# A change to a kernel

A Trainium2 kernel in raw Bass. Each change is traced through the code before it is run; then its result is given, and at the end why.

## The inputs

The reference program's inputs, by name, type and shape:

~~~text
x: float32 [64, 256, 256]
ctx_1024: float32 [64, 120, 256]
L0_xattn_Wq: float32 [256, 256]
L0_xattn_bq: float32 [256]
L0_xattn_Wk: float32 [256, 256]
L0_xattn_bk: float32 [256]
L0_xattn_Wv: float32 [256, 256]
L0_xattn_bv: float32 [256]
L0_xattn_Wo: float32 [256, 256]
L0_xattn_bo: float32 [256]
L0_xattn_ln_gamma: float32 [256]
L0_xattn_ln_beta: float32 [256]
L1_xattn_enc_in_w: float32 [768, 256]
L1_xattn_enc_in_b: float32 [768]
L1_xattn_enc_out_w: float32 [256, 256]
L1_xattn_enc_out_b: float32 [256]
L1_xattn_enc_ff1_w: float32 [1024, 256]
L1_xattn_enc_ff1_b: float32 [1024]
L1_xattn_enc_ff2_w: float32 [256, 1024]
L1_xattn_enc_ff2_b: float32 [256]
L1_xattn_enc_n1_s: float32 [256]
L1_xattn_enc_n1_b: float32 [256]
L1_xattn_enc_n2_s: float32 [256]
L1_xattn_enc_n2_b: float32 [256]
L1_xattn_enc_rel: float32 [256, 16]
L1_xattn_dec_sa_in_w: float32 [768, 256]
L1_xattn_dec_sa_in_b: float32 [768]
L1_xattn_dec_sa_out_w: float32 [256, 256]
L1_xattn_dec_sa_out_b: float32 [256]
L1_xattn_dec_ca_in_w: float32 [768, 256]
L1_xattn_dec_ca_in_b: float32 [768]
L1_xattn_dec_ca_out_w: float32 [256, 256]
L1_xattn_dec_ca_out_b: float32 [256]
L1_xattn_dec_ff1_w: float32 [1024, 256]
L1_xattn_dec_ff1_b: float32 [1024]
L1_xattn_dec_ff2_w: float32 [256, 1024]
L1_xattn_dec_ff2_b: float32 [256]
L1_xattn_dec_n1_s: float32 [256]
L1_xattn_dec_n1_b: float32 [256]
L1_xattn_dec_n2_s: float32 [256]
L1_xattn_dec_n2_b: float32 [256]
L1_xattn_dec_n3_s: float32 [256]
L1_xattn_dec_n3_b: float32 [256]
L1_xattn_dec_rel_self: float32 [256, 16]
L1_xattn_dec_rel_cross: float32 [256, 16]
~~~

## The kernel

This version passes the check below. Parts that the changes do not touch are left out, as marked.

~~~python
from contextlib import ExitStack
import concourse.bass as bass
from concourse import mybir
F32 = mybir.dt.float32
BF16 = mybir.dt.bfloat16
ALU = mybir.AluOpType
ACT = mybir.ActivationFunctionType
AX = mybir.AxisListType
NB, LQ, D = 64, 256, 256
LK = 120
H, HD = 16, 16
DFF = 1024
P = 128
KC = D // P
TQ = LQ // P
FC = DFF // P
SCALE = 1.0 / HD ** 0.5
MASKED = -1.0e30
EPS_L0, EPS_L1 = 1e-5, 1e-6
ENC, XA, SA, CA = range(4)
COLS = ["enc_bq", "enc_bk", "xa_bq", "xa_bk", "sa_bq", "sa_bk", "ca_bq", "ca_bk",
        "enc_n1_s", "enc_n1_b", "enc_n2_s", "enc_n2_b",
        "dec_n1_s", "dec_n1_b", "dec_n2_s", "dec_n2_b", "dec_n3_s", "dec_n3_b"]
COL = {name: KC * i for i, name in enumerate(COLS)}
COL["enc_ff1"] = KC * len(COLS)
COL["dec_ff1"] = COL["enc_ff1"] + FC
NCOL = COL["dec_ff1"] + FC
ROWS = ["enc_bv", "enc_bo", "enc_ff2", "xa_bv", "xa_bo", "gamma", "beta", "sa_bv", "sa_bo", "ca_bv", "ca_bo", "dec_ff2"]
ROW = {name: i for i, name in enumerate(ROWS)}
PRE = ["enc", "xa", "sa", "ca"]
LINE = 384
def queries(a):
    return LK if a == ENC else LQ
def key_tile(a):
    return P if a == SA else LK
def keys(a):
    return LQ if a == SA else LK
def query_tiles(a):
    return 1 if a == ENC else TQ
def chain_of(a):
    return "A" if a in (ENC, XA) else "B"
def units(a):
    if a == ENC:
        return [(g, 0, 4, 0, 0, LK) for g in range(4)]
    return [x for g in range(4) for x in [(g, 0, 2, 0, 0, LQ), (g, 2, 2, 0, 0, LQ)]
            + [(g, 0, 4, 1, P, LQ - P)] * (a == SA)]
def max_tiles(a):
    if a == ENC:
        return [(0, g, 0, 4, LK) for g in range(4)]
    if a != SA:
        return [(t, g, 0, 4, LK) for t in range(TQ) for g in range(4)]
    return ([(0, g, 0, 4, P) for g in range(4)]
            + [(1, 2 * c + r, v, 2, 2 * P) for c in range(2) for v in (0, 2) for r in range(2)])
def prepare(a, kinds):
    return [(k, a) for k in kinds] + [("mx", a, i) for i in range(len(max_tiles(a)))]
def softmax(a):
    n, out = len(units(a)) // 4, [("mt", a)]
    for u in range(4 * n):
        out.append(("st", a, u))
        if u and u % n == 0:
            out.append(("pv", a, u // n - 1))
    return out + [("pv", a, 3)] + [("tq", a, t) for t in range(query_tiles(a))] + [("tc", a), ("o", a)]
CHAIN_A = ([("ct",), ("ln", "E1"), ("xt",), ("et", ENC)] + prepare(ENC, "qkv") + softmax(ENC) + [("ln", "E2")]
           + [("et", "ff")] + prepare(XA, "qkv") + [("f1", "A", 0), ("f1", "A", 1)] + softmax(XA)[:4]
           + [("f2", "A")] + softmax(XA)[4:] + [("ln", "L0"), ("mem",)])
CHAIN_B = ([("affine",), ("ln", "D1"), ("yt", SA)] + prepare(SA, "qkv") + softmax(SA) + [("ln", "D2")]
           + [("k", CA), ("v", CA), ("yt", CA)] + prepare(CA, "q") + softmax(CA) + [("ln", "D3"), ("yt", "ff")]
           + [("f1", "B", j) for j in range(4)] + [("f2", "B")])
def weight(s):
    k = s[0]
    a = s[1] if len(s) > 1 else None
    enc = a in (ENC, "A")
    return {"ct": .6, "xt": 1.2, "et": 2, "yt": 2.5, "mem": 1, "ln": 5, "affine": 2, "q": 1.2 if enc else 2.4,
            "k": 2.5 if enc else 3, "v": .8 if enc else 1.8, "mx": .7, "mt": 2.5, "st": 1.2, "pv": 1.0 if enc else 1.4,
            "tq": 1.2, "tc": 2, "o": 1.5 if enc else 2.5, "f1": 1.8, "f2": 3}[k]
def merge(a, b):
    out, i, j, ta, tb = [], 0, 0, 0.0, 0.0
    wa, wb = sum(map(weight, a)), sum(map(weight, b))
    while i < len(a) or j < len(b):
        if j == len(b) or (i < len(a) and ta / wa < tb / wb):
            out.append(a[i])
            ta += weight(a[i])
            i += 1
        else:
            out.append(b[j])
            tb += weight(b[j])
            j += 1
    return out
ORDER = merge(CHAIN_A, CHAIN_B)
CHAIN = {s: "A" for s in CHAIN_A} | {s: "B" for s in CHAIN_B}
GENERAL = {"ct": "act", "xt": "act", "et": "act", "yt": "act", "mem": "act", "q": "act", "k": "dve", "v": "dve",
           "mt": "act", "tq": "dve", "tc": "act", "o": "dve", "f1": "act", "f2": "dve"}
NBANK = {"gp": 2, "mx": 2, "st": 2, "ot": 2}
def ring(kinds):
    return [s for s in ORDER if s[0] in kinds]
RINGS = {"gp": ring(GENERAL), "mx": ring(["mx"]), "st": ring(["st"]), "ot": ring(["pv"])}
RING_OF = {s: r for r, xs in RINGS.items() for s in xs}
MR = 64 + 8
SLOTS = {"A": 3, "B": 5}
UNITS = {c: [s for s in ORDER if s[0] == "st" and CHAIN[s] == c] for c in "AB"}
assert all(len(UNITS[c]) % SLOTS[c] == 0 for c in "AB")
def before(step, ring_name, size, phase):
    xs = RINGS[ring_name]
    at = xs.index(step)
    for i in range(at - 1, -1, -1):
        if i % size == at % size and CHAIN[xs[i]] in phase:
            return xs[i], True
    was = {"A": "", "AB": "AB", "B": "AB"}[phase]
    for i in range(len(xs) - 1, -1, -1):
        if i % size == at % size and CHAIN[xs[i]] in was:
            return xs[i], False
    return None, False
def unit_slot(a, u):
    c = chain_of(a)
    return 3 * (c == "B") + UNITS[c].index(("st", a, u)) % SLOTS[c]
def value_step(a, u):
    return ("pv", a, 4 * u // len(units(a)))
for c in "AB":
    for was, s in zip(UNITS[c], UNITS[c][SLOTS[c]:]):
# ... lines 120 to 122 left out
def build(nc, x, ctxt, wm, wff1, wff2, cols, rows, rel_up, rel_down, out):
    with ExitStack() as stack:
        def sb(name, shape, dt=F32):
            return stack.enter_context(nc.sbuf_tensor(name, shape, dt))
        def ps(name, shape):
            return stack.enter_context(nc.psum_tensor(name, shape, F32))
        def sem(name):
            return stack.enter_context(nc.semaphore(name))
        w_sb = sb("w_sb", [P, 16, KC, D])
# ... lines 132 to 134 left out
        row_sb = sb("row_sb", [P, len(ROWS), D])
        ident = sb("ident", [P, P])
        identb = sb("identb", [P, P], BF16)
        head_mask = sb("head_mask", [P, 4])
        pick = sb("pick", [P, 8, P], BF16)
        exponent = sb("exponent", [P, TQ])
        tk = {ENC: sb("tk_enc", [P, H, LK]), SA: sb("tk_sa", [P, H, LQ]), CA: sb("tk_ca", [P, H, LQ])}
        tq = {ENC: sb("tq_enc", [P, H, LK], BF16), SA: sb("tq_sa", [P, H, LQ], BF16), CA: sb("tq_ca", [P, H, LQ], BF16)}
        X = sb("X", [P, TQ, D])
        C = sb("C", [P, 1, D])
        CT = sb("CT", [P, KC, LK])
        ET = sb("ET", [P, KC, LK])
        XT = sb("XT", [P, KC, LQ])
        MEMT = sb("MEMT", [P, KC, LK])
        Y = sb("Y", [P, TQ, D])
        YT = sb("YT", [P, KC, LQ])
        XN = {c: sb("XN" + c, [P, TQ, D]) for c in "AB"}
        CN = XN
        QT = {c: sb("QT" + c, [P, KC, LQ]) for c in "AB"}
        XE = QT["A"][:, 0:1, :]
        QR = {c: sb("QR" + c, [P, KC, LQ], BF16) for c in "AB"}
        KM = {c: sb("KM" + c, [P, KC, 4, w]) for c, w in (("A", LK), ("B", LQ))}
        KR = {c: sb("KR" + c, [P, KC, 4, w], BF16) for c, w in (("A", LK), ("B", LQ))}
        V = {c: sb("V" + c, [P, n, H, HD + 1]) for c, n in (("A", 1), ("B", 2))}
        OC = {c: sb("OC" + c, [P, 4, LQ]) for c in "AB"}
        NM = {c: sb("NM" + c, [P, TQ, MR]) for c in "AB"}
        MT = {c: sb("MT" + c, [P, LQ], BF16) for c in "AB"}
        HID = {"A": OC["A"][:].rearrange("p g n -> p (g n)")[:, 0:FC * LK].rearrange("p (m n) -> p m n", m=FC),
               "B": KM["B"][:].rearrange("p c v n -> p (c v) n")}
        PR = sb("PR", [P, sum(SLOTS.values()), 512])
# ... lines 165 to 169 left out
        PS = {"gp": ps("GP", [P, 2, 512]), "mx": ps("MX", [P, 2, 512]), "st": ps("ST", [P, 2, 512]),
              "ot": ps("OT", [P, 2, 512])}
        lines = nc.dram_tensor("lines", [6, H, LINE], F32, kind="Internal").ap()
        def signal(name, labels):
            return {"sem": sem(name), "at": {x: i + 1 for i, x in enumerate(labels)}, "n": len(labels)}
        def of(chain, kinds, engine=None):
            return [s for s in {"A": CHAIN_A, "B": CHAIN_B}[chain]
                    if s[0] in kinds and (engine is None or GENERAL[s[0]] == engine)]
        LN = {"A": ["E1", "E2", "L0"], "B": ["D1", "D2", "D3"]}
        ln_tiles = {l: 1 if l[0] == "E" else TQ for c in "AB" for l in LN[c]}
        ln_labels = {c: [(l, t) for l in LN[c] for t in range(ln_tiles[l])] for c in "AB"}
        pre_labels = {"A": ["enc_bo", "xa_bo", "enc_ff2"], "B": ["sa_bo", "ca_bo", "dec_ff2"]}
        biased = {c: [s for s in of(c, ["st"]) if s[1] != XA] for c in "AB"}
        full = {c: signal("full" + c, of(c, list(GENERAL) + ["mx", "st", "pv"])) for c in "AB"}
        act_done = {c: signal("act_done" + c, of(c, GENERAL, "act")) for c in "AB"}
        dve_done = {c: signal("dve_done" + c, of(c, GENERAL, "dve")) for c in "AB"}
        mx_done = {c: signal("mx_done" + c, of(c, ["mx"])) for c in "AB"}
        st_biased = {c: signal("st_biased" + c, biased[c]) for c in "AB"}
        p_ready = {c: signal("p_ready" + c, of(c, ["st"])) for c in "AB"}
        oc_ready = {c: signal("oc_ready" + c, of(c, ["pv"])) for c in "AB"}
        den_ready = {c: signal("den_ready" + c, of(c, ["tq"])) for c in "AB"}
        qr_ready = {c: signal("qr_ready" + c, of(c, ["q"])) for c in "AB"}
        kr_ready = {c: signal("kr_ready" + c, of(c, ["k"])) for c in "AB"}
        stats = {c: signal("stats" + c, ln_labels[c]) for c in "AB"}
        aggr = {c: signal("aggr" + c, ln_labels[c]) for c in "AB"}
        eps_added = {c: signal("eps_added" + c, LN[c]) for c in "AB"}
        rstd_ready = {c: signal("rstd_ready" + c, LN[c]) for c in "AB"}
        xn_ready = {c: signal("xn_ready" + c, ln_labels[c]) for c in "AB"}
        pre_added = {c: signal("pre_added" + c, pre_labels[c]) for c in "AB"}
        affine = signal("affine", ["gamma", "beta"])
        chain_of_signal = {id(v[c]): c for v in (full, act_done, dve_done, mx_done, st_biased, p_ready, oc_ready,
                                                 den_ready, qr_ready, kr_ready, stats, aggr, eps_added, rstd_ready,
                                                 xn_ready, pre_added) for c in "AB"}
        chain_of_signal[id(affine)] = "B"
        c_loaded, x_loaded, stored = ({"sem": sem(n), "at": {n: 16}, "n": 16} for n in ("c_loaded", "x_loaded", "stored"))
        chain_of_signal |= {id(c_loaded): "A", id(x_loaded): "A", id(stored): "B"}
        credited = {
            "vector": [dve_done["B"], mx_done["B"], st_biased["B"], den_ready["B"], stats["B"], aggr["B"], xn_ready["B"],
                       affine],
            "scalar": [act_done["B"], p_ready["B"], oc_ready["B"]],
            "tensor": [full["B"]],
            "gpsimd": [qr_ready["B"], kr_ready["B"], eps_added["B"], rstd_ready["B"], pre_added["B"]],
            "sync": [stored],
        }
        w_loaded, built, lines_out, toep = sem("w_loaded"), sem("built"), sem("lines_out"), sem("toep")
        made, ident_made, flip_made = sem("made"), sem("ident_made"), sem("flip_made")
        flip_full, flip_out, zeroed = sem("flip_full"), sem("flip_out"), sem("zeroed")
        settled = {nc.vector: sem("dve_settled"), nc.gpsimd: sem("pool_settled"), nc.sync: sem("sp_settled")}
        block = stack.enter_context(nc.Block())
        def wait(eng, sig, label, it, now=True):
            c = chain_of_signal[id(sig)]
            if isinstance(it, int):
                if it == -1 and (c == "B" or not now):
                    return
                assert not (it == NB - 1 and c == "A" and now)
            eng.wait_ge(sig["sem"], it * sig["n"] + (sig["n"] if now else 0) + sig["at"][label])
        def wait_place(eng, step, it, phase):
            r = RING_OF[step]
            was, same = before(step, r, NBANK[r], phase)
            if was is None:
                return
            c = CHAIN[was]
            if r == "gp":
                sig = (act_done if GENERAL[was[0]] == "act" else dve_done)[c]
            elif r == "mx":
                sig = mx_done[c]
            elif r == "ot":
# ... lines 237 to 240 left out
        def bank(step):
            r = RING_OF[step]
            return PS[r][:, RINGS[r].index(step) % NBANK[r], :]
        def passes(eng, body):
            body(-1, "A")
            with eng.Fori(0, NB - 1) as it:
                body(it, "AB")
            body(NB - 1, "B")
        def steps(phase):
            return [s for s in ORDER if CHAIN[s] in phase]
        def settle(eng):
            eng.sem_inc(settled[eng], 1)
        def col(name, c):
            return col_sb[:, COL[name] + c:COL[name] + c + 1]
        REL = [ENC, SA, CA]
        prw = PR[:].rearrange("p s n -> p (s n)")
        rel_sb = prw[0:H, 0:3 * 512].rearrange("h (r d e) -> h r d e", r=3, d=2)
        stage_big = w_stage = KM["B"][:].rearrange("p c v n -> p (c v n)")
        homes = [b[0:H].rearrange("h c n -> h (c n)")[:, 0:LINE] for b in (XN["A"], XN["B"], QT["A"], QT["B"], XT, YT)]
        tables = []
        for a in REL:
            w = LK if a == ENC else LQ
            tables += [(tk[a], w, 0), (tq[a], w, P if a == ENC else 0)]
        flip = Y[:, 0, 0:P]
        HB = 8
        def block_heads(w):
            return 4 if w == LK else 2
        N_FLIP = sum(H // block_heads(w) for _, w, _ in tables)
        def line(i):
            return homes[i]
        @block.sync
        def _(sp):
            sp.dma_start(w_sb[:].rearrange("p m c n -> p m (c n)"), wm).then_inc(w_loaded, 16)
            sp.dma_start(ff1_sb[:].rearrange("p m c n -> p m (c n)"), wff1).then_inc(w_loaded, 16)
            sp.dma_start(ff2_sb[:].rearrange("p m c n -> p m (c n)"), wff2).then_inc(w_loaded, 16)
            sp.dma_start(col_sb[:], cols).then_inc(w_loaded, 16)
            sp.dma_start(row_sb[:].rearrange("p r d -> p (r d)"),
                         bass.AP(rows.tensor, 0, [[0, P], [1, len(ROWS) * D]])).then_inc(w_loaded, 16)
            for r in range(3):
                sp.dma_start(rel_sb[:, r, 0, :], rel_up[r]).then_inc(toep, 16)
                sp.dma_start(rel_sb[:, r, 1, :], rel_down[r]).then_inc(toep, 16)
            sp.wait_ge(built, 6)
            for i in range(6):
                sp.dma_start(lines[i], line(i)).then_inc(lines_out, 16)
            sp.wait_ge(lines_out, 96)
            done = 0
            for j, (tab, w, off) in enumerate(tables):
                for h0 in range(0, H, HB):
                    if done:
                        sp.wait_ge(flip_out, done)
                    sp.dma_start(stage_big[:, 0:HB * w].rearrange("p (h w) -> p h w", h=HB),
                                 bass.AP(lines.tensor, j * H * LINE + h0 * LINE + off,
                                         [[1, P], [LINE, HB], [1, w]])).then_inc(toep, 16)
                    done += HB // block_heads(w)
            for s in credited["sync"]:
                sp.sem_inc(s["sem"], s["n"])
            def body(it, phase):
                if "A" in phase:
                    wait(sp, full["A"], ("mem",), it, False)
                    settle(sp)
                    nb = it + 1
                    sp.dma_start(C[0:LK, :, :], ctxt[bass.ds(nb, 1)].rearrange("b k d -> k b d")).then_inc(c_loaded["sem"], 16)
                    wait(sp, xn_ready["A"], ("L0", TQ - 1), it, False)
                    settle(sp)
                    sp.dma_start(X[:], x[bass.ds(nb, 1)].rearrange("b (t p) d -> p (b t) d", p=P)).then_inc(x_loaded["sem"], 16)
                if "B" in phase:
                    wait(sp, dve_done["B"], ("f2", "B"), it)
                    settle(sp)
                    sp.dma_start(out[bass.ds(it, 1)].rearrange("b (t p) d -> p (b t) d", p=P), Y[:]).then_inc(stored["sem"], 16)
            passes(sp, body)
            wait(sp, stored, "stored", NB - 1)
        @block.tensor
        def _(pe):
            mm, tr = nc.tensor.matmul, nc.tensor.transpose
            pe.wait_ge(w_loaded, 80)
            pe.wait_ge(ident_made, 4)
            pe.wait_ge(made, 4)
            pe.wait_ge(zeroed, 7)
            pe.wait_ge(flip_made, 2)
            n_block = n_load = 0
            for tab, w, _ in tables:
                nh = block_heads(w)
                for h0 in range(0, H, HB):
                    n_load += 1
                    pe.wait_ge(toep, 16 * (6 + n_load))
                    for q in range(HB // nh):
# ... lines 327 to 329 left out
                        mm(PS["gp"][:, n_block % 2, 0:nh * w], flip, stage_big[:, nh * w * q:nh * w * (q + 1)],
                           start=True, stop=True).then_inc(flip_full, 1)
            pe.wait_ge(flip_out, N_FLIP)
            for s in credited["tensor"]:
                pe.sem_inc(s["sem"], s["n"])
            def transposes(b_, src, nt, n_tiles):
                for c in range(KC):
                    for t in range(n_tiles):
                        at = nt * (n_tiles * c + t)
                        i = tr(b_[:, at:at + nt], src[0:nt, t, P * c:P * (c + 1)], ident[0:nt, 0:nt])
                return i
            def project(b_, w, src, n):
                for c in range(KC):
                    for k in range(KC):
                        i = mm(b_[:, n * c:n * (c + 1)], w[:, k, P * c:P * (c + 1)], src[:, k, 0:n],
                               start=k == 0, stop=k == KC - 1)
                return i
            def project_tokens(b_, w, src, nt, n_tiles, n_k=KC):
                for t in range(n_tiles):
                    for k in range(n_k):
                        i = mm(b_[0:nt, D * t:D * (t + 1)], src[:, k, nt * t:nt * (t + 1)], w[:, k, :],
                               start=k == 0, stop=k == n_k - 1)
                return i
            def body(it, phase):
                for s in steps(phase):
# ... lines 355 to 376 left out
                    elif kind == "k":
                        if a == CA:
                            wait(pe, act_done["A"], ("mem",), it, False)
                        else:
                            wait(pe, act_done[ch], {ENC: ("et", ENC), XA: ("ct",), SA: ("yt", SA)}[a], it)
                    elif kind == "mx" and s[2] == 0:
                        wait(pe, qr_ready[ch], ("q", a), it)
                        wait(pe, kr_ready[ch], ("k", a), it)
                    elif kind == "mt":
                        wait(pe, mx_done[ch], ("mx", a, len(max_tiles(a)) - 1), it)
                    elif kind == "st" and s[2] == 0:
                        wait(pe, act_done[ch], ("mt", a), it)
                    elif kind == "pv":
                        wait(pe, p_ready[ch], ("st", a, len(units(a)) * (s[2] + 1) // 4 - 1), it)
# ... lines 391 to 417 left out
                    elif kind == "mx":
                        t, g, v, nh, n_keys = max_tiles(a)[s[2]]
                        c, r = divmod(g, 2)
                        half = slice(64 * r, 64 * r + 64)
                        o = b_[0:nt, 0:nh * n_keys].rearrange("p (h k) -> p h k", h=nh)
                        if a != XA:
                            h0, j0 = 4 * g + v, 0 if a == ENC else P - P * t
                            mm(o, identb[0:nt, 0:nt], tq[a][0:nt, h0:h0 + nh, j0:j0 + n_keys], start=True, stop=False)
                        i = mm(o, QR[ch][half, c, P * t:P * t + nt], KR[ch][half, c, v:v + nh, 0:n_keys],
                               start=a == XA, stop=True)
                    elif kind == "mt":
                        for t in range(query_tiles(a)):
                            i = tr(b_[0:MR, P * t:P * t + nt], NM[ch][0:nt, t, :], ident[0:nt, 0:nt])
                    elif kind == "st":
                        g, v0, nh, kt, q0, nq = units(a)[s[2]]
                        c, r = divmod(g, 2)
                        half = slice(64 * r, 64 * r + 64)
                        for j in range(nh):
                            o = b_[0:nk, nq * j:nq * (j + 1)]
                            mm(o, pick[half, 4 * c + v0 + j, 0:nk], MT[ch][half, q0:q0 + nq], start=True, stop=False)
                            i = mm(o, KM[ch][half, c, v0 + j, P * kt:P * kt + nk], QT[ch][half, c, q0:q0 + nq],
                                   start=False, stop=True)
                    elif kind == "pv":
                        us = [(u, x) for u, x in enumerate(units(a)) if x[0] == s[2]]
# ... lines 442 to 467 left out
                    i.then_inc(full[ch]["sem"], 1)
            passes(pe, body)
        @block.scalar
        def _(act):
            copy = nc.scalar.copy
            n_block = 0
            for tab, w, _ in tables:
                nh = block_heads(w)
                for q in range(H // nh):
                    n_block += 1
                    act.wait_ge(flip_full, n_block)
                    copy(tab[:, nh * q:nh * (q + 1), :],
                         PS["gp"][:, n_block % 2, 0:nh * w].rearrange("p (h w) -> p h w", h=nh)).then_inc(flip_out, 1)
            act.wait_ge(w_loaded, 80)
            for s in credited["scalar"]:
                act.sem_inc(s["sem"], s["n"])
            def affine_features(b_, dst, scale, bias):
                n = dst.shape[2]
                for c in range(KC):
                    i = nc.scalar.activation(dst[:, c, :], b_[:, n * c:n * (c + 1)], ACT.Identity, bias=col(bias, c),
                                             scale=1.0 if scale is None else col(scale, c))
                return i
            def body(it, phase):
                for s in steps(phase):
                    kind, ch = s[0], CHAIN[s]
                    a = s[1] if len(s) > 1 else None
                    if kind == "st":
                        g, v0, nh, kt, q0, nq = units(a)[s[2]]
                        dst = PR[0:key_tile(a), unit_slot(a, s[2]), 0:nh * nq]
                        src = dst
                        if a == XA:
                            wait(act, full[ch], s, it)
                            src = bank(s)[0:LK, 0:nh * nq]
                        else:
                            wait(act, st_biased[ch], s, it)
                        nc.scalar.activation(dst, src, ACT.Exp).then_inc(p_ready[ch]["sem"], 1)
                        continue
                    if kind == "pv":
                        wait(act, full[ch], s, it)
                        nq = queries(a)
                        copy(OC[ch][:, s[2], 0:nq], bank(s)[:, 0:nq]).then_inc(oc_ready[ch]["sem"], 1)
                        continue
                    if GENERAL.get(kind) != "act":
                        continue
                    b_ = bank(s)
                    wait(act, full[ch], s, it)
                    if kind in ("ct", "xt", "mem", "tc"):
                        dst = {"ct": CT, "xt": XT, "mem": MEMT}.get(kind) or (ET if a == ENC else XT if a == XA else YT)
                        n = dst.shape[2]
                        if kind == "mem":
                            wait(act, full["B"], ("v", CA), it)
                        i = copy(dst[:].rearrange("p c n -> p (c n)"), b_[:, 0:KC * n])
                    elif kind == "et":
                        n = "1" if a == ENC else "2"
                        i = affine_features(b_, ET[:], f"enc_n{n}_s", f"enc_n{n}_b")
                    elif kind == "yt":
                        n = {SA: "1", CA: "2", "ff": "3"}[a]
                        i = affine_features(b_, YT[:], f"dec_n{n}_s", f"dec_n{n}_b")
                    elif kind == "q":
                        i = affine_features(b_, QT[ch][:, :, 0:queries(a)], None, PRE[a] + "_bq")
                    elif kind == "mt":
                        nq = queries(a)
                        i = copy(MT[ch][0:MR, 0:nq], b_[0:MR, 0:nq])
                    elif kind == "f1":
                        n, per = (LK, FC // 2) if ch == "A" else (LQ, FC // 4)
                        for m in range(per):
                            mi = per * s[2] + m
                            i = nc.scalar.activation(HID[ch][:, mi, :], b_[:, n * m:n * (m + 1)], ACT.Relu,
                                                     bias=col("enc_ff1" if ch == "A" else "dec_ff1", mi), scale=1.0)
                    i.then_inc(act_done[ch]["sem"], 1)
            passes(act, body)
        @block.vector
        def _(dve):
            tt, ts, cp = nc.vector.tensor_tensor, nc.vector.tensor_scalar, nc.vector.tensor_copy
            for c in "AB":
                nc.vector.memset(NM[c][:], 0.0).then_inc(zeroed, 1)
                nc.vector.memset(V[c][:], 1.0).then_inc(zeroed, 1)
                nc.vector.memset(MT[c][:], 0.0).then_inc(zeroed, 1)
            nc.vector.memset(PS["ot"][:], 0.0).then_inc(zeroed, 1)
            dve.wait_ge(toep, 96)
            for r in range(3):
                up, down = rel_sb[:, r, 0, :], rel_sb[:, r, 1, :]
# ... lines 550 to 563 left out
                else:
                    nc.vector.memset(lq_[:, LINE - 1:LINE], 0.0)
                    cp(lq_[:, 2 * P - 1:LINE - 1], up[:, P:2 * P]).then_inc(built, 1)
            dve.wait_ge(ident_made, 3)
            cp(identb[:], ident[:]).then_inc(ident_made, 1)
            dve.wait_ge(ident_made, 4)
            cp(pick[0:64], identb[0:64, 0:8].rearrange("p (i o) -> p i o", o=1).broadcast_to([64, 8, P])).then_inc(made, 1)
            cp(pick[64:P], identb[64:P, 64:72].rearrange("p (i o) -> p i o", o=1).broadcast_to([64, 8, P])).then_inc(made, 1)
            nc.vector.tensor_reduce(head_mask[:], ident[:].rearrange("p (r v d) -> p v r d", r=2, v=4), AX.XY,
                                    ALU.add).then_inc(made, 1)
            dve.wait_ge(made, 3)
            ts(head_mask[:], head_mask[:], SCALE, None, ALU.mult).then_inc(made, 1)
            dve.wait_ge(made, 4)
            dve.wait_ge(w_loaded, 80)
            dve.wait_ge(flip_out, N_FLIP)
            dve.wait_ge(zeroed, 7)
            for s in credited["vector"]:
                dve.sem_inc(s["sem"], s["n"])
            def normalise(l, ch, it):
                src, dst, np_ = {"E": (C, XE, LK), "L": (X, XN["A"], P), "D": (Y, XN["B"], P)}[l[0]]
                source = {"E1": (c_loaded, "c_loaded"), "E2": (dve_done["A"], ("o", ENC)), "L0": (dve_done["A"], ("o", XA)),
                          "D1": (affine, "beta"), "D2": (dve_done["B"], ("o", SA)), "D3": (dve_done["B"], ("o", CA))}[l]
                wait(dve, *source, it)
                for t in range(ln_tiles[l]):
                    nc.vector.bn_stats(st6[ch][0:np_, t, :], src[0:np_, t, :]).then_inc(stats[ch]["sem"], 1)
                wait(dve, stats[ch], (l, ln_tiles[l] - 1), it)
                settle(dve)
                for t in range(ln_tiles[l]):
                    nc.vector.bn_aggr(mv[ch][0:np_, t, :], st6[ch][0:np_, t, :]).then_inc(aggr[ch]["sem"], 1)
                wait(dve, rstd_ready[ch], l, it)
                for t in range(ln_tiles[l]):
                    ts(dst[0:np_, t, :], src[0:np_, t, :], mv[ch][0:np_, t, 0:1], rstd[ch][0:np_, t:t + 1],
                       ALU.subtract, ALU.mult).then_inc(xn_ready[ch]["sem"], 1)
            def body(it, phase):
                for s in steps(phase):
# ... lines 599 to 605 left out
                        tt(Y[:], XN["A"][:], gam, ALU.mult).then_inc(affine["sem"], 1)
                        wait(dve, affine, "gamma", it)
                        tt(Y[:], Y[:], bet, ALU.add).then_inc(affine["sem"], 1)
# ... lines 609 to 617 left out
                                                AX.X, ALU.max, negate=True).then_inc(mx_done[ch]["sem"], 1)
                    elif kind == "st" and a != XA:
                        g, v0, nh, kt, q0, nq = units(a)[s[2]]
                        nk, h0 = key_tile(a), 4 * g + v0
                        wait(dve, full[ch], s, it)
                        tt(PR[0:nk, unit_slot(a, s[2]), 0:nh * nq].rearrange("p (h q) -> p h q", h=nh),
                           bank(s)[0:nk, 0:nh * nq].rearrange("p (h q) -> p h q", h=nh),
                           tk[a][0:nk, h0:h0 + nh, 0:nq], ALU.add).then_inc(st_biased[ch]["sem"], 1)
                    elif GENERAL.get(kind) == "dve":
                        b_ = bank(s)
                        wait(dve, full[ch], s, it)
                        if kind == "k":
                            w = keys(a)
                            for c in range(KC):
                                for v in range(4):
                                    i = ts(KM[ch][:, c, v, 0:w], b_[:, w * c:w * (c + 1)], col(PRE[a] + "_bk", c),
                                           head_mask[:, v:v + 1], ALU.add, ALU.mult)
                        elif kind == "v":
                            nk = key_tile(a)
                            bv = row_sb[0:nk, ROW[PRE[a] + "_bv"], :].rearrange("p (h d) -> p h d", h=H)
                            for t in range(keys(a) // nk):
                                i = tt(V[ch][0:nk, t, :, 0:HD], b_[0:nk, D * t:D * (t + 1)].rearrange("p (h d) -> p h d", h=H),
                                       bv, ALU.add)
                        elif kind == "tq":
                            nt = LK if a == ENC else P
                            tqs = of(ch, ["tq"])
# ... lines 644 to 653 left out
                            nc.vector.reciprocal(rd, o[:, :, HD:HD + 1]).then_inc(den_ready[ch]["sem"], 1)
# ... lines 655 to 663 left out
                        i.then_inc(dve_done[ch]["sem"], 1)
            passes(dve, body)
        @block.gpsimd
        def _(pool):
            nc.gpsimd.memset(ident[:], 0.0).then_inc(ident_made, 1)
            pool.wait_ge(ident_made, 1)
            nc.gpsimd.affine_select(out=ident[:], in_=ident[:], compare_op=ALU.not_equal, fill=1.0, base=0,
                                    pattern=[[-1, P]], channel_multiplier=1).then_inc(ident_made, 1)
            nc.gpsimd.memset(exponent[:], -0.5).then_inc(ident_made, 1)
            nc.gpsimd.memset(flip, 0.0).then_inc(flip_made, 1)
            pool.wait_ge(flip_made, 1)
            nc.gpsimd.affine_select(out=flip, in_=flip, compare_op=ALU.not_equal, fill=1.0, base=1 - P,
                                    pattern=[[1, P]], channel_multiplier=1).then_inc(flip_made, 1)
            pool.wait_ge(ident_made, 3)
            pool.wait_ge(w_loaded, 80)
            for s in credited["gpsimd"]:
                pool.sem_inc(s["sem"], s["n"])
            def inverse_deviation(l, ch, it):
                n_t, np_ = ln_tiles[l], LK if l[0] == "E" else P
                eps = EPS_L0 if l == "L0" else EPS_L1
                wait(pool, aggr[ch], (l, n_t - 1), it)
                settle(pool)
                nc.gpsimd.tensor_scalar(ve[ch][0:np_, 0:n_t], mv[ch][0:np_, 0:n_t, 1], eps, 1.0, ALU.add,
                                        ALU.mult).then_inc(eps_added[ch]["sem"], 1)
                wait(pool, eps_added[ch], l, it)
                nc.gpsimd.tensor_tensor(rstd[ch][0:np_, 0:n_t], ve[ch][0:np_, 0:n_t], exponent[0:np_, 0:n_t],
                                        ALU.pow).then_inc(rstd_ready[ch]["sem"], 1)
            def add_row(name, dst, ch):
                np_, n_t, _ = dst.shape
                r = row_sb[0:np_, ROW[name]:ROW[name] + 1, :].broadcast_to([np_, n_t, D])
                nc.gpsimd.tensor_tensor(dst, dst, r, ALU.add).then_inc(pre_added[ch]["sem"], 1)
            def body(it, phase):
                for s in steps(phase):
                    kind, ch = s[0], CHAIN[s]
                    a = s[1] if len(s) > 1 else None
                    if kind == "ln":
                        inverse_deviation(a, ch, it)
                    elif kind == "q":
                        w = queries(a)
                        wait(pool, act_done[ch], s, it)
                        settle(pool)
                        nc.gpsimd.tensor_copy(QR[ch][:, :, 0:w], QT[ch][:, :, 0:w]).then_inc(qr_ready[ch]["sem"], 1)
                        if a == ENC:
                            wait(pool, full["A"], ("ct",), it)
                            wait(pool, xn_ready["A"], ("E1", 0), it)
                            add_row("enc_bo", C[0:LK, :, :], ch)
                            wait(pool, full["A"], ("xt",), it)
                            add_row("xa_bo", X[:], ch)
                        elif a == XA:
                            wait(pool, xn_ready["A"], ("E2", 0), it)
                            add_row("enc_ff2", C[0:LK, :, :], ch)
                        else:
                            wait(pool, xn_ready["B"], ("D1" if a == SA else "D2", TQ - 1), it)
                            add_row(PRE[a] + "_bo", Y[:], ch)
                    elif kind == "k":
                        w = keys(a)
                        wait(pool, dve_done[ch], s, it)
                        settle(pool)
                        nc.gpsimd.tensor_copy(KR[ch][:, :, :, 0:w], KM[ch][:, :, :, 0:w]).then_inc(kr_ready[ch]["sem"], 1)
                    elif s == ("yt", "ff"):
                        wait(pool, xn_ready["B"], ("D3", TQ - 1), it)
                        add_row("dec_ff2", Y[:], ch)
            passes(pool, body)
_ATT = ["enc", "xa", "sa", "ca"]
def kernel(**inputs):
# ... lines 729 to 745 left out
    def chunks(m):
        return m.reshape(-1, P, m.shape[1]).transpose(1, 0, 2).reshape(P, -1)
# ... lines 748 to 766 left out
    for name, a in arrays.items():
        a = _np.ascontiguousarray(a)
        feed[f"in_{name}"] = a
        args.append(nc.dram_tensor(f"in_{name}", a.shape, _mybir.dt.from_np(a.dtype), kind="ExternalInput").ap())
    args.append(nc.dram_tensor("out_0", (NB, LQ, D), _mybir.dt.float32, kind="ExternalOutput").ap())
# ... lines 772 to 775 left out
~~~

## The check

Each version is built for the chip and then run in the instruction-level simulator with its race detector on. The run must end, and the outputs must be finite and agree with the reference within bounds. A version can fail by a data race, a semaphore race, a deadlock, NaN or inf, wrong values, a read of memory that it has not written, or a refusal by the build. The simulator fills memory that was never written with NaN and refuses most reads of bytes that still belong to an earlier tile. The race detector takes semaphore waits and drains, with what follows from them, as order. Queue order serves between TensorE's matmuls and transposes, except in the row-tile case below; on another engine it does not order a compute instruction's write after an earlier compute instruction's read, whatever the distance. It also counts as data races, when nothing orders them, two engines on one PSUM bank and 32-partition quadrant, reads included; two matmuls from different row tiles of one tiling mode into one bank and quadrant; and two Pool instructions in which different Q7 cores both read or both write the same 16 partitions, the cores being counted from each operand's start partition. A wait on an engine's compute instruction covers its earlier compute instructions. Most reads of SBUF or PSUM bytes last written under another tensor's name are refused, padding included.

## Change 1, to the kernel above

~~~diff
--- before.py
+++ after.py
@@ -19,13 +19,14 @@
 EPS_L0, EPS_L1 = 1e-5, 1e-6
 ENC, XA, SA, CA = range(4)
 COLS = ["enc_bq", "enc_bk", "xa_bq", "xa_bk", "sa_bq", "sa_bk", "ca_bq", "ca_bk",
+        "enc_bv", "xa_bv", "sa_bv", "ca_bv",
         "enc_n1_s", "enc_n1_b", "enc_n2_s", "enc_n2_b",
         "dec_n1_s", "dec_n1_b", "dec_n2_s", "dec_n2_b", "dec_n3_s", "dec_n3_b"]
 COL = {name: KC * i for i, name in enumerate(COLS)}
 COL["enc_ff1"] = KC * len(COLS)
 COL["dec_ff1"] = COL["enc_ff1"] + FC
 NCOL = COL["dec_ff1"] + FC
-ROWS = ["enc_bv", "enc_bo", "enc_ff2", "xa_bv", "xa_bo", "gamma", "beta", "sa_bv", "sa_bo", "ca_bv", "ca_bo", "dec_ff2"]
+ROWS = ["enc_bo", "xa_bo", "sa_bo", "ca_bo", "enc_ff2", "dec_ff2", "gamma", "beta"]
 ROW = {name: i for i, name in enumerate(ROWS)}
 PRE = ["enc", "xa", "sa", "ca"]
 LINE = 384
@@ -136,7 +137,7 @@
         ident = sb("ident", [P, P])
         identb = sb("identb", [P, P], BF16)
         head_mask = sb("head_mask", [P, 4])
-        pick = sb("pick", [P, 8, P], BF16)
+        bk_mask = sb("bk_mask", [P, 4, KC, 4])
         exponent = sb("exponent", [P, TQ])
         tk = {ENC: sb("tk_enc", [P, H, LK]), SA: sb("tk_sa", [P, H, LQ]), CA: sb("tk_ca", [P, H, LQ])}
         tq = {ENC: sb("tq_enc", [P, H, LK], BF16), SA: sb("tq_sa", [P, H, LQ], BF16), CA: sb("tq_ca", [P, H, LQ], BF16)}
@@ -150,13 +151,13 @@
         YT = sb("YT", [P, KC, LQ])
         XN = {c: sb("XN" + c, [P, TQ, D]) for c in "AB"}
         CN = XN
-        QT = {c: sb("QT" + c, [P, KC, LQ]) for c in "AB"}
-        XE = QT["A"][:, 0:1, :]
-        QR = {c: sb("QR" + c, [P, KC, LQ], BF16) for c in "AB"}
+        QT = {c: sb("QT" + c, [P, KC, 2, LQ]) for c in "AB"}
+        QR = {c: sb("QR" + c, [P, KC, 2, LQ], BF16) for c in "AB"}
         KM = {c: sb("KM" + c, [P, KC, 4, w]) for c, w in (("A", LK), ("B", LQ))}
         KR = {c: sb("KR" + c, [P, KC, 4, w], BF16) for c, w in (("A", LK), ("B", LQ))}
         V = {c: sb("V" + c, [P, n, H, HD + 1]) for c, n in (("A", 1), ("B", 2))}
         OC = {c: sb("OC" + c, [P, 4, LQ]) for c in "AB"}
+        XE = OC["A"][:, 0:1, :]
         NM = {c: sb("NM" + c, [P, TQ, MR]) for c in "AB"}
         MT = {c: sb("MT" + c, [P, LQ], BF16) for c in "AB"}
         HID = {"A": OC["A"][:].rearrange("p g n -> p (g n)")[:, 0:FC * LK].rearrange("p (m n) -> p m n", m=FC),
@@ -205,13 +206,15 @@
         chain_of_signal |= {id(c_loaded): "A", id(x_loaded): "A", id(stored): "B"}
         credited = {
             "vector": [dve_done["B"], mx_done["B"], st_biased["B"], den_ready["B"], stats["B"], aggr["B"], xn_ready["B"],
-                       affine],
-            "scalar": [act_done["B"], p_ready["B"], oc_ready["B"]],
+                       qr_ready["B"], affine],
+            "scalar": [act_done["B"], p_ready["B"], oc_ready["B"], kr_ready["B"]],
             "tensor": [full["B"]],
-            "gpsimd": [qr_ready["B"], kr_ready["B"], eps_added["B"], rstd_ready["B"], pre_added["B"]],
+            "gpsimd": [eps_added["B"], rstd_ready["B"], pre_added["B"]],
             "sync": [stored],
         }
         w_loaded, built, lines_out, toep = sem("w_loaded"), sem("built"), sem("lines_out"), sem("toep")
+        bk_masked = sem("bk_masked")
+        bv_spread, bo_full, bo_added = sem("bv_spread"), sem("bo_full"), sem("bo_added")
         made, ident_made, flip_made = sem("made"), sem("ident_made"), sem("flip_made")
         flip_full, flip_out, zeroed = sem("flip_full"), sem("flip_out"), sem("zeroed")
         settled = {nc.vector: sem("dve_settled"), nc.gpsimd: sem("pool_settled"), nc.sync: sem("sp_settled")}
@@ -229,6 +232,10 @@
             if was is None:
                 return
             c = CHAIN[was]
+            if was[0] == "q":
+                wait(eng, qr_ready[c], was, it, same)
+            if was[0] == "k":
+                wait(eng, kr_ready[c], was, it, same)
             if r == "gp":
                 sig = (act_done if GENERAL[was[0]] == "act" else dve_done)[c]
             elif r == "mx":
@@ -256,18 +263,22 @@
         prw = PR[:].rearrange("p s n -> p (s n)")
         rel_sb = prw[0:H, 0:3 * 512].rearrange("h (r d e) -> h r d e", r=3, d=2)
         stage_big = w_stage = KM["B"][:].rearrange("p c v n -> p (c v n)")
-        homes = [b[0:H].rearrange("h c n -> h (c n)")[:, 0:LINE] for b in (XN["A"], XN["B"], QT["A"], QT["B"], XT, YT)]
+        homes = [b[0:H].rearrange("h c n -> h (c n)")[:, 0:LINE] for b in (XN["A"], XN["B"], OC["A"], OC["B"], XT, YT)]
         tables = []
         for a in REL:
             w = LK if a == ENC else LQ
             tables += [(tk[a], w, 0), (tq[a], w, P if a == ENC else 0)]
         flip = Y[:, 0, 0:P]
+        N_ZEROED = 11
         HB = 8
         def block_heads(w):
             return 4 if w == LK else 2
         N_FLIP = sum(H // block_heads(w) for _, w, _ in tables)
         def line(i):
             return homes[i]
+        def bv_cols(a, c):
+            return XT[:].rearrange("p c n -> p (c n)")[:, P * c:P * (c + 1)] if a % 2 == 0 else (
+                YT[:].rearrange("p c n -> p (c n)")[:, P * c:P * (c + 1)])
         @block.sync
         def _(sp):
             sp.dma_start(w_sb[:].rearrange("p m c n -> p m (c n)"), wm).then_inc(w_loaded, 16)
@@ -314,8 +325,8 @@
             mm, tr = nc.tensor.matmul, nc.tensor.transpose
             pe.wait_ge(w_loaded, 80)
             pe.wait_ge(ident_made, 4)
-            pe.wait_ge(made, 4)
-            pe.wait_ge(zeroed, 7)
+            pe.wait_ge(made, 2)
+            pe.wait_ge(zeroed, N_ZEROED)
             pe.wait_ge(flip_made, 2)
             n_block = n_load = 0
             for tab, w, _ in tables:
@@ -330,6 +341,14 @@
                         mm(PS["gp"][:, n_block % 2, 0:nh * w], flip, stage_big[:, nh * w * q:nh * w * (q + 1)],
                            start=True, stop=True).then_inc(flip_full, 1)
             pe.wait_ge(flip_out, N_FLIP)
+            for a in range(4):
+                pe.wait_ge(bv_spread, a + 1)
+                if a >= 2:
+                    pe.wait_ge(bo_added, a - 1)
+                for c in range(KC):
+                    i = mm(PS["gp"][:, a % 2, 0:D], bv_cols(a, c), w_sb[:, 4 * a + 3, c, :], start=c == 0, stop=c == KC - 1)
+                i.then_inc(bo_full, 1)
+            pe.wait_ge(bo_added, 4)
             for s in credited["tensor"]:
                 pe.sem_inc(s["sem"], s["n"])
             def transposes(b_, src, nt, n_tiles):
@@ -418,12 +437,11 @@
                     elif kind == "mx":
                         t, g, v, nh, n_keys = max_tiles(a)[s[2]]
                         c, r = divmod(g, 2)
-                        half = slice(64 * r, 64 * r + 64)
                         o = b_[0:nt, 0:nh * n_keys].rearrange("p (h k) -> p h k", h=nh)
                         if a != XA:
                             h0, j0 = 4 * g + v, 0 if a == ENC else P - P * t
                             mm(o, identb[0:nt, 0:nt], tq[a][0:nt, h0:h0 + nh, j0:j0 + n_keys], start=True, stop=False)
-                        i = mm(o, QR[ch][half, c, P * t:P * t + nt], KR[ch][half, c, v:v + nh, 0:n_keys],
+                        i = mm(o, QR[ch][:, c, r, P * t:P * t + nt], KR[ch][:, c, v:v + nh, 0:n_keys],
                                start=a == XA, stop=True)
                     elif kind == "mt":
                         for t in range(query_tiles(a)):
@@ -431,11 +449,11 @@
                     elif kind == "st":
                         g, v0, nh, kt, q0, nq = units(a)[s[2]]
                         c, r = divmod(g, 2)
-                        half = slice(64 * r, 64 * r + 64)
                         for j in range(nh):
                             o = b_[0:nk, nq * j:nq * (j + 1)]
-                            mm(o, pick[half, 4 * c + v0 + j, 0:nk], MT[ch][half, q0:q0 + nq], start=True, stop=False)
-                            i = mm(o, KM[ch][half, c, v0 + j, P * kt:P * kt + nk], QT[ch][half, c, q0:q0 + nq],
+                            at = 64 * r + 4 * c + v0 + j
+                            mm(o, identb[:, at:at + 1].broadcast_to([P, nk]), MT[ch][:, q0:q0 + nq], start=True, stop=False)
+                            i = mm(o, KM[ch][:, c, v0 + j, P * kt:P * kt + nk], QT[ch][:, c, r, q0:q0 + nq],
                                    start=False, stop=True)
                     elif kind == "pv":
                         us = [(u, x) for u, x in enumerate(units(a)) if x[0] == s[2]]
@@ -479,13 +497,14 @@
                     copy(tab[:, nh * q:nh * (q + 1), :],
                          PS["gp"][:, n_block % 2, 0:nh * w].rearrange("p (h w) -> p h w", h=nh)).then_inc(flip_out, 1)
             act.wait_ge(w_loaded, 80)
+            act.wait_ge(bk_masked, 8)
             for s in credited["scalar"]:
                 act.sem_inc(s["sem"], s["n"])
             def affine_features(b_, dst, scale, bias):
                 n = dst.shape[2]
                 for c in range(KC):
                     i = nc.scalar.activation(dst[:, c, :], b_[:, n * c:n * (c + 1)], ACT.Identity, bias=col(bias, c),
-                                             scale=1.0 if scale is None else col(scale, c))
+                                             scale=col(scale, c))
                 return i
             def body(it, phase):
                 for s in steps(phase):
@@ -507,10 +526,18 @@
                         nq = queries(a)
                         copy(OC[ch][:, s[2], 0:nq], bank(s)[:, 0:nq]).then_inc(oc_ready[ch]["sem"], 1)
                         continue
-                    if GENERAL.get(kind) != "act":
+                    if GENERAL.get(kind) != "act" and kind != "k":
                         continue
                     b_ = bank(s)
                     wait(act, full[ch], s, it)
+                    if kind == "k":
+                        w = keys(a)
+                        for c in range(KC):
+                            for v in range(4):
+                                i = nc.scalar.activation(KR[ch][:, c, v, 0:w], b_[:, w * c:w * (c + 1)], ACT.Identity,
+                                                         bias=bk_mask[:, a, c, v:v + 1], scale=head_mask[:, v:v + 1])
+                        i.then_inc(kr_ready[ch]["sem"], 1)
+                        continue
                     if kind in ("ct", "xt", "mem", "tc"):
                         dst = {"ct": CT, "xt": XT, "mem": MEMT}.get(kind) or (ET if a == ENC else XT if a == XA else YT)
                         n = dst.shape[2]
@@ -524,7 +551,12 @@
                         n = {SA: "1", CA: "2", "ff": "3"}[a]
                         i = affine_features(b_, YT[:], f"dec_n{n}_s", f"dec_n{n}_b")
                     elif kind == "q":
-                        i = affine_features(b_, QT[ch][:, :, 0:queries(a)], None, PRE[a] + "_bq")
+                        w = queries(a)
+                        for c in range(KC):
+                            for r in range(2):
+                                half = slice(64 * r, 64 * r + 64)
+                                i = nc.scalar.activation(QT[ch][half, c, r, 0:w], b_[half, w * c:w * (c + 1)], ACT.Identity,
+                                                         bias=col(PRE[a] + "_bq", c)[half], scale=1.0)
                     elif kind == "mt":
                         nq = queries(a)
                         i = copy(MT[ch][0:MR, 0:nq], b_[0:MR, 0:nq])
@@ -543,6 +575,8 @@
                 nc.vector.memset(NM[c][:], 0.0).then_inc(zeroed, 1)
                 nc.vector.memset(V[c][:], 1.0).then_inc(zeroed, 1)
                 nc.vector.memset(MT[c][:], 0.0).then_inc(zeroed, 1)
+                nc.vector.memset(QT[c][:], 0.0).then_inc(zeroed, 1)
+                nc.vector.memset(QR[c][:], 0.0).then_inc(zeroed, 1)
             nc.vector.memset(PS["ot"][:], 0.0).then_inc(zeroed, 1)
             dve.wait_ge(toep, 96)
             for r in range(3):
@@ -567,16 +601,27 @@
             dve.wait_ge(ident_made, 3)
             cp(identb[:], ident[:]).then_inc(ident_made, 1)
             dve.wait_ge(ident_made, 4)
-            cp(pick[0:64], identb[0:64, 0:8].rearrange("p (i o) -> p i o", o=1).broadcast_to([64, 8, P])).then_inc(made, 1)
-            cp(pick[64:P], identb[64:P, 64:72].rearrange("p (i o) -> p i o", o=1).broadcast_to([64, 8, P])).then_inc(made, 1)
             nc.vector.tensor_reduce(head_mask[:], ident[:].rearrange("p (r v d) -> p v r d", r=2, v=4), AX.XY,
                                     ALU.add).then_inc(made, 1)
-            dve.wait_ge(made, 3)
+            dve.wait_ge(made, 1)
             ts(head_mask[:], head_mask[:], SCALE, None, ALU.mult).then_inc(made, 1)
-            dve.wait_ge(made, 4)
+            dve.wait_ge(made, 2)
             dve.wait_ge(w_loaded, 80)
+            for a in range(4):
+                for c in range(KC):
+                    ts(bk_mask[:, a, c, :], head_mask[:], col(PRE[a] + "_bk", c), None, ALU.mult).then_inc(bk_masked, 1)
             dve.wait_ge(flip_out, N_FLIP)
-            dve.wait_ge(zeroed, 7)
+            for a in range(4):
+                if a >= 2:
+                    dve.wait_ge(bo_full, a - 1)
+                for c in range(KC):
+                    i = cp(bv_cols(a, c), col(PRE[a] + "_bv", c).broadcast_to([P, P]))
+                i.then_inc(bv_spread, 1)
+            for a in range(4):
+                dve.wait_ge(bo_full, a + 1)
+                bo = row_sb[:, ROW[PRE[a] + "_bo"], :]
+                tt(bo, PS["gp"][:, a % 2, 0:D], bo, ALU.add).then_inc(bo_added, 1)
+            dve.wait_ge(zeroed, N_ZEROED)
             for s in credited["vector"]:
                 dve.sem_inc(s["sem"], s["n"])
             def normalise(l, ch, it):
@@ -623,6 +668,15 @@
                         tt(PR[0:nk, unit_slot(a, s[2]), 0:nh * nq].rearrange("p (h q) -> p h q", h=nh),
                            bank(s)[0:nk, 0:nh * nq].rearrange("p (h q) -> p h q", h=nh),
                            tk[a][0:nk, h0:h0 + nh, 0:nq], ALU.add).then_inc(st_biased[ch]["sem"], 1)
+                    elif kind == "q":
+                        w = queries(a)
+                        wait(dve, full[ch], s, it)
+                        for c in range(KC):
+                            for r in range(2):
+                                half = slice(64 * r, 64 * r + 64)
+                                i = ts(QR[ch][half, c, r, 0:w], bank(s)[half, w * c:w * (c + 1)],
+                                       col(PRE[a] + "_bq", c)[half], None, ALU.add)
+                        i.then_inc(qr_ready[ch]["sem"], 1)
                     elif GENERAL.get(kind) == "dve":
                         b_ = bank(s)
                         wait(dve, full[ch], s, it)
@@ -634,10 +688,9 @@
                                            head_mask[:, v:v + 1], ALU.add, ALU.mult)
                         elif kind == "v":
                             nk = key_tile(a)
-                            bv = row_sb[0:nk, ROW[PRE[a] + "_bv"], :].rearrange("p (h d) -> p h d", h=H)
-                            for t in range(keys(a) // nk):
-                                i = tt(V[ch][0:nk, t, :, 0:HD], b_[0:nk, D * t:D * (t + 1)].rearrange("p (h d) -> p h d", h=H),
-                                       bv, ALU.add)
+                            n = keys(a) // nk
+                            i = cp(V[ch][0:nk, 0:n, :, 0:HD],
+                                   b_[0:nk, 0:D * n].rearrange("p (t h d) -> p t h d", t=n, h=H))
                         elif kind == "tq":
                             nt = LK if a == ENC else P
                             tqs = of(ch, ["tq"])
@@ -699,10 +752,6 @@
                     if kind == "ln":
                         inverse_deviation(a, ch, it)
                     elif kind == "q":
-                        w = queries(a)
-                        wait(pool, act_done[ch], s, it)
-                        settle(pool)
-                        nc.gpsimd.tensor_copy(QR[ch][:, :, 0:w], QT[ch][:, :, 0:w]).then_inc(qr_ready[ch]["sem"], 1)
                         if a == ENC:
                             wait(pool, full["A"], ("ct",), it)
                             wait(pool, xn_ready["A"], ("E1", 0), it)
@@ -715,11 +764,6 @@
                         else:
                             wait(pool, xn_ready["B"], ("D1" if a == SA else "D2", TQ - 1), it)
                             add_row(PRE[a] + "_bo", Y[:], ch)
-                    elif kind == "k":
-                        w = keys(a)
-                        wait(pool, dve_done[ch], s, it)
-                        settle(pool)
-                        nc.gpsimd.tensor_copy(KR[ch][:, :, :, 0:w], KM[ch][:, :, :, 0:w]).then_inc(kr_ready[ch]["sem"], 1)
                     elif s == ("yt", "ff"):
                         wait(pool, xn_ready["B"], ("D3", TQ - 1), it)
                         add_row("dec_ff2", Y[:], ch)
~~~

### Trace

1. The diff, in order.
 - COLS gains four `bv` names; ROWS shrinks from 12 to 8.
 - `pick` goes; `bk_mask` [P,4,KC,4] comes.
 - QT and QR gain an axis of 2; XE moves from QT["A"] to OC["A"].
 - `credited`: qr_ready to vector, kr_ready to scalar. New semaphores: bk_masked, bv_spread, bo_full, bo_added.
 - wait_place gains waits on qr_ready and kr_ready.
 - `homes` 2 and 3 become OC; N_ZEROED = 11; bv_cols uses XT and YT.
 - PE prologue: `made` 2, a bv·Wo product into GP banks 0 and 1.
 - `mx` and `st` contract over 128 rows; `pick` becomes an identb column broadcast.
 - ACT writes KR and the q halves; DVE writes QR, four memsets, bk_mask, the bv spread and the bo add; V becomes a copy; Pool loses both copies.

2. Space. QT per chain grows from 2·256·4 = 2048 B to 4096, QR from 1024 to 2048; two chains add 6144 B. `pick` frees 8·128·2 = 2048, row_sb frees 4·1024 = 4096, bk_mask adds 128, col_sb adds 8·4 = 32. Net is 6144 + 160 − 6144 = +160 B per partition. The left-out allocations keep a total from being formed; growth is small.

3. Startup counters. `zeroed`: per chain NM, V, MT, QT, QR make 5, times two, plus OT = 11, equal to N_ZEROED. `made`: tensor_reduce 1, ts 2; PE waits 2. bk_masked: 4·2 = 8, and ACT waits 8. ident_made: two Pool selects and the exponent memset make 3, identb 4. All match.

4. Do the QT/QR memsets meet the lines? The old homes included QT; now `XN, XN, OC, OC, XT, YT`. OC holds 4·256 = 1024 elements, and rearranging `h c n` gives LINE = 384. The DVE writes them in the prologue, and the line DMA reads after built ≥ 6. OC is next written by ACT in `pv` and by DVE through XE in E1. PE waits flip_out, whose blocks follow toep, which follows `lines_out` 96. DVE passes flip_out N_FLIP, hence those reads are ordered. No memset of NM, V, MT, QT, QR or OT touches OC, so up to the line DMA reads the homes are written only by the builders, whose omitted lines write whole lines as with the old homes.

5. bv spread. XT and YT are homes 4 and 5; DVE writes them after flip_out N_FLIP, past lines_out. bv_cols(a,c) is 128 columns of a flat 512: c=0 at 0:128, c=1 at 128:256. For a=2, DVE waits bo_full ≥ 1, that is matmul a=0 done, before rewriting XT; a=3 waits bo_full ≥ 2 for YT. `bv_spread` increments on the c=1 copy only; the criterion takes a wait on an engine's instruction as covering earlier ones. Is there a circular wait? DVE spreads a=2 after bo_full 1; PE a=0 needs only bv_spread 1, a=1 needs 2. PE a=2 needs bv_spread 3 and bo_added 1; DVE spreads a=3 after bo_full 2, then bo_added after bo_full 1. No cycle. `bo_full` is incremented by matmul a, in order.

6. bo banks. PE a=0 writes GP bank 0, last used by the flip blocks, read by ACT; PE has waited flip_out N_FLIP. DVE reads bank a%2 after bo_full a+1. With a=0: bo_full ≥ 1 while PE may write bank 1 for a=1: different bank. PE a=2 waits bo_added 1, a=3 waits 2. Then PE waits bo_added 4 before any main-loop GP use. The product: lhsT[k, m] = bv[k] for all m, so out[m,n] = sum bv·Wo. Slot 4a+3 must be Wo; PRE order and "16" agree with q,k,v,o, though the projection lines are left out. Adding bv·Wo to bo is exact because attention weights sum to one.

7. Do readers of row_sb wait for the bo add? Pool `add_row("enc_bo")` runs after full["A"] ("ct",), which follows PE's bo_added 4. `add_row("xa_bo")` waits full too. `sa_bo` waits xn_ready["B"] D1, written by DVE after all bo adds, and each bo add signals. Is the DVE add itself ordered for that? xn_ready is a later DVE instruction, and a wait covers earlier ones. dec_ff2 and enc_ff2 are untouched rows. bo adds in place need w_loaded 80, which DVE holds.

8. XT, YT reuse: the first main write is ACT `xt`/`yt` after full, after bo_added 4 and so after the last bo matmuls. Y holds `flip` in column 0:128, PE read before flip_out; unaffected.

9. XE in OC["A"]. normalise E1 and E2 write OC["A"][0:120, 0, 0:256]; PE's transposes for `et` read it. What else occupies OC["A"] then? `pv` results feed `tq`, and HID["A"] lives across OC for f1/f2 as FC·LK = 960 elements of 1024. For E1 of batch it+1: the preceding readers are tq XA on PE from batch it (it precedes L0). DVE's E1 follows DVE's handling of `o` XA, which waited full(o XA), past the PE tq reads. For E2: it follows dve_done (o, ENC), past tq ENC. Then `et ff` must read XE before f1 writes HID: ACT f1 waits full(f1), later on PE than et's transposes; PE order covers. In CHAIN_A, f1 comes before `softmax(XA)[4:]`, whose `pv` overwrites OC. softmax(XA) = mt, st0, st1, st2, then [4:] begins with pv 0, after f2. ACT's pv XA waits full(pv), after f2 on PE. At `pv` ENC after E1: ACT pv is later than full of xt/et. Same-engine write after write is covered through PE. ACT writing OC after DVE XE write: full(et) covers that via PE's wait on xn_ready.

10. E1 DVE write versus ACT's earlier OC write: oc_ready through PE tq, full. HID write from ACT f1, E1 after it: PE f2 waited act_done, and DVE f2 waited full. Closed. XE is tested against the first trip too: OC["A"] was DVE-written as a home by the same engine and read by a completed DMA. XE shape: OC[:,0:1,:] is [P,1,256], as before.

11. QT with zeros. q writes QT[half, c, r, 0:w] with half = 64r, leaving the opposite half zero. DVE zeroes the whole of both tensors at start. Does ACT's first q write order after the DVE memset? ACT waits full(q), PE passed zeroed 11. `mx` contracts over 128 rows: QR[:,c,r] zero in the other half, so KR rows of the other half contribute zero. Those KR rows are finite: ACT writes all 128 partitions. The head mask repeats with period: ident viewed (r v d), r=2, v=4, d=16 summed over r and d gives mask[p,v] = 1 if (p mod 64)//16 = v. Good.

12. `st` bias. at = 64r + 4c + v0 + j; identb column at broadcast over nk selects MT row `at`. Formerly pick[64:] used columns 64:72 on rows 64:128, the same row. MR = 72, so MT rows to 71 are written, rest zeroed; the largest at is 64+4+3 = 71. All 128 rows now contract, zeros elsewhere. A step-0 free dimension as stationary is an element step, which the Trainium skill allows within −1023 to 1024 for fast load; dim 0 keeps a partition step. NM is zeroed and its unused columns stay 0, so MT is finite.

13. bank reuse by q and k: `q` now has two readers, ACT and DVE, on one GP bank. Question: do both run at once? ACT's q waits full(q) and reads b_[half, ...]; DVE's q waits the same full(q) and reads bank(s)[half, ...]. Nothing makes one wait for the other: ACT signals act_done, DVE signals qr_ready, and neither waits the other before reading. The same holds for `k`: ACT reads b_ for KR after full(k), DVE reads for KM after full(k). The Trainium skill's PSUM page says any two different engines on one bank × quadrant at once collide, ScalarE read with VectorE read included, and the check counts this.

14. Could something order them indirectly? For ENC q, step ("q", ENC) is the first of `prepare`; PE issues q once, full fires, and both queues have it as their next GP item of that kind. DVE's earlier work (E1 normalise) and ACT's (et ENC) end before. No line in either branch waits on act_done or dve_done. The branch for `k` in ACT has only `wait(act, full[ch], s, it)`. Unordered in every pass.

15. The added waits in wait_place order the next PE writer behind both readers, so that side closes. `mx` for PE waits qr_ready and kr_ready; `st` needs QT and KM, and its act_done wait on mt with omitted lines covers q, while dve_done for KM rests on omitted lines or on v. WAR on KR: ACT k of the next attention waits full(k), after PE's mx.

16. Forecast: the values work out, the counters match and no cycle was found. The fault met first is the ACT and DVE pair reading the same GP bank and all four quadrants for `k` and `q` with only full[ch] before each. It is unordered on every schedule, so a race detector should report a PSUM bank conflict on the first pass.

Verdict before the run: it fails with a data race (chance of passing: 5 in 100).

### Result

The version failed with a data race.

~~~text
PsumBankConflict: PSUM bank conflict (core 0): Activation READ(GP) and the earlier DVE READ(GP) both use PSUM bank 1, partitions 0-31, and nothing orders them: the earlier instruction is DVE instruction #62 and engine Activation is only synchronized with DVE instructions through #59.
Prior Instruction I-2603 : DVE TensorScalarPtr out=[dt.bfloat16@QRA_set+512:[[1024, 64], [1, 120]]] in=[dt.float32@GP_set+632:[[1024, 64], [1, 120]], dt.float32@col_sb_set+1:[[60, 64], [1, 1]]] op0=AluOpType.add reverse0=False op1=AluOpType.bypass reverse1=False apply_transpose=False is_tensor_scalar_addr=False is_scalar_tensor_tensor=False is_tensor_tensor_scan=False negate_second_output=False 
Current Instruction I-1924 : ACT Activation wait:S[fullA]>=4 out=[dt.float32@QTA_set:[[1024, 64], [1, 120]]] in=[dt.float32@GP_set+512:[[1024, 64], [1, 120]], dt.float32@col_sb_set:[[60, 64], [1, 1]], 1, 0] func=ActivationFunctionType.Identity 
~~~

## Trying a fix

Steps 13 and 14 found it: I-2603, DVE #62, writes QRA and I-1924 writes QTA, both reading GP bank 1, with Activation synchronized only through #59. DVE must wait for act_done on q; the unreported twin k needs kr_ready. Both waits sit on DVE, so neither pair waits mutually.

~~~diff
--- before.py
+++ after.py
@@ -672,4 +672,5 @@
                         w = queries(a)
                         wait(dve, full[ch], s, it)
+                        wait(dve, act_done[ch], s, it)
                         for c in range(KC):
                             for r in range(2):
@@ -683,4 +684,5 @@
                         if kind == "k":
                             w = keys(a)
+                            wait(dve, kr_ready[ch], s, it)
                             for c in range(KC):
                                 for v in range(4):
~~~

ACT signals its last q or k read before DVE starts its own, and wait_place already holds the next PE writer behind both. ACT needs only full[ch] at these steps, and both engines follow ORDER, so no cycle arises. Counts and space stay unchanged. The main risk is a second fault hidden behind this early stop, in the XE move or in left-out lines; the printed orderings make passing more likely. Chance of passing: 77 in 100.

The patched version passed the check.

The run confirms that both waits together clear the check, with the rest of change 1 in place; it was not run on a chip. The patch cures the fault and keeps the whole change, but gives up any overlap of the two reads. The `k` wait was not tested alone, though its printed branches have the same shape. "DVE must wait" is too strong: ACT waiting on `qr_ready` would also order the `q` pair. That `wait_place` holds the next PE writer behind both readers rests partly on left-out lines: its calls, and its last lines after `sig` is chosen, are not printed.

## Why change 1 failed

The rule is in the check's text and in the Trainium skill's PSUM page: a ScalarE read with a VectorE read on one bank and quadrant raised the collision error on trn2 and mostly returned wrong data. Before the change, Pool copied QR and KR from QT and KM in SBUF after `act_done` or `dve_done`, so one engine read the bank.

On a chip the values read would be at risk when the reads overlap, which is likely here, since both readers start from the same semaphore.

The trace in hindsight. Step 13 decided it, with step 14 showing that no line orders the two readers. The failing run stopped at `q` and so did not reach `k` as a report.

Step 3 has one false phrase: "Two Pool selects and the exponent memset make 3". The code increments `ident_made` for the memset of `ident`, one `affine_select` and the memset of `exponent`; the sum of 3 stands.

The other recounted numbers hold: +160 B, 11 for `zeroed`, 960 of 1024, 71 as the largest row. Step 4 leaned on the omitted line builders, steps 9 and 10 on omitted PE waits such as those on `xn_ready`, `oc_ready` and `act_done`, and step 6 on unprinted weight slots. Step 15 is wrong that the order for KM rests on omitted lines or on `v`: PE's printed wait on `mx_done` at `mt` covers the earlier `k` instructions of DVE, and `st` follows on PE. The printed wait on `act_done` for `mt` likewise covers ACT's earlier writes of QT. The patched version keeps the bv product, XE in OC["A"], the memsets of QT and QR and the identb broadcast as change 1 wrote them, and it passed; the run bears these parts out together, and none of them alone.

To carry over. When a change makes a second engine consume a matmul result directly from PSUM, check that their reads of one bank and quadrant are ordered, directly or through other waits; a shared wait on the matmul alone leaves them unordered.
